# A change to a kernel

A Trainium2 kernel in raw Bass. Each change is traced through the code before it is run; then its result is given, and at the end why.

## The inputs

From the reference program:

~~~python
kernel_name = 'mk_adj_resnorm_d2_adj_r2_271b53'
~~~

The reference program's inputs, by name, type and shape:

~~~text
x: float32 [8, 1024, 128]
adj: float32 [1024, 1024]
L0_gnn_others_weight: float32 [128, 128]
L0_gnn_self_weight: float32 [128, 128]
L0_gnn_att_weight: float32 [256, 1]
L1_gnn_w3_w: float32 [128, 256]
L1_gnn_w3_b: float32 [128]
L1_gnn_u3_w: float32 [128, 128]
L1_gnn_u3_b: float32 [128]
L1_gnn_w4_w: float32 [128, 256]
L1_gnn_w4_b: float32 [128]
L1_gnn_w5_w: float32 [128, 256]
L1_gnn_w5_b: float32 [128]
L1_gnn_u5_w: float32 [128, 128]
L1_gnn_u5_b: float32 [128]
~~~

## The kernel

This version passes the check below. Parts that the changes do not touch are left out, as marked.

~~~python
from contextlib import ExitStack
from concourse import mybir
F32 = mybir.dt.float32
F32R = mybir.dt.float32r
ALU = mybir.AluOpType
ACT = mybir.ActivationFunctionType
AX_X = mybir.AxisListType.X
P = 128
NEG_BIG = -9000000000000000.0
ALPHA = 0.1
EPS = 1e-5
STEPS = 5
def two_layers(nc, x, adj, others_w, self_w, att_w, w3, w3_b, u3, u3_b, w4, w4_b, w5, w5_b, u5, u5_b, out):
    B, N, D = x.shape
    assert D == P and N % (2 * P) == 0 and B % 2 == 0
    NT = N // P
    HT = NT // 2
    H = N // 2
    assert H * 4 == 2048
    PAIRS = B // 2
    with ExitStack() as top:
        def psum(name):
            return top.enter_context(nc.psum_tensor(name, [P, H], F32))
        def sem(name):
            return top.enter_context(nc.semaphore(name))
        def sb(name, shape, dt=F32, ctx=top):
            return ctx.enter_context(nc.sbuf_tensor(name, shape, dt))
        bank = [psum(f"bank{i}") for i in range(8)]
        adjT = sb("adjT", [P, NT, N], F32R)
        x1 = sb("x1", [P, B, NT, D])
        ident = sb("ident", [P, P])
# ... lines 32 to 37 left out
        with ExitStack() as l0:
            def sb0(name, shape, dt=F32):
                return sb(name, shape, dt, l0)
# ... lines 41 to 50 left out
            gates = sb0("gates", [P, 5, D])
            wo = sb0("wo", [P, D])
            ws = sb0("ws", [P, D])
            woT = sb0("woT", [P, D])
            att = sb0("att", [P, 2])
            att_rep = sb0("att_rep", [P, 3, D])
            wa_row = sb0("wa_row", [P, 2 * D])
            wa_rep = sb0("wa_rep", [P, D])
            x_in = sb0("x_in", [P, 2, HT, 2, D])
            c_product = sb0("c_product", [P, HT, 2 * D])
            xT = sb0("xT", [P, 2, N])
            s_row = sb0("s_row", [P, N])
            v_row = sb0("v_row", [P, 2, 2, H])
            c_raw = sb0("c_raw", [P, HT])
            c_lr = sb0("c_lr", [P, HT])
            c_col = sb0("c_col", [P, 2, 2, HT])
# ... lines 67 to 80 left out
            y = sb0("y", [P, 2, NT, D])
            ystat = sb0("ystat", [P, NT, 6])
            ymv = sb0("ymv", [P, 2, NT, 2])
            yc = sb0("yc", [P, NT, D])
            yve = sb0("yve", [P, 2, NT])
            yrs = sb0("yrs", [P, NT])
            bT, bH, bV, bO = bank[0:2], bank[2:4], bank[4:6], bank[6:8]
            turn_bank = (bO[0], bO[1], bH[0], bH[1])
            adj_loaded = [sem(f"adj_loaded_{i}") for i in range(NT)]
            first_loaded = sem("first_loaded")
            ws_loaded = sem("ws_loaded")
            gates_loaded = sem("gates_loaded")
            gates_summed = sem("gates_summed")
            gates_split = sem("gates_split")
            gates_pe = sem("gates_pe")
            x_loaded = [sem("x_loaded_even"), sem("x_loaded_odd")]
            const_ready = sem("const_ready")
            setup_dve = sem("setup_dve")
# ... lines 99 to 102 left out
            degree_step = sem("degree_step")
            mask_ready = sem("mask_ready")
            xT_in_psum = sem("xT_in_psum")
            xT_copied = sem("xT_copied")
            s_in_psum = sem("s_in_psum")
            s_copied = sem("s_copied")
            c_step = sem("c_step")
            c_ready = sem("c_ready")
            v_ready = sem("v_ready")
# ... lines 112 to 116 left out
            prob_used = sem("prob_used")
# ... lines 118 to 122 left out
            glo_ready = sem("glo_ready")
            o_in_psum = sem("o_in_psum")
            yT_ready = sem("yT_ready")
# ... lines 126 to 133 left out
            with nc.Block() as block:
                @block.sync
                def _(sp):
                    sp.dma_start(wo[:], others_w).then_inc(first_loaded, 16)
                    for i in range(2):
                        sp.dma_start(att[:, i:i + 1], att_w[i * D:(i + 1) * D, :]).then_inc(first_loaded, 16)
                    sp.dma_start(x_in[:, 0], x[0].rearrange("(q p a) f -> p q a f", p=P, a=2)).then_inc(x_loaded[0], 16)
                    for q in range(NT):
                        sp.dma_start(adj_in[:, q, :], adj[q * P:(q + 1) * P, :]).then_inc(adj_loaded[q], 16)
                    sp.dma_start(x_in[:, 1], x[1].rearrange("(q p a) f -> p q a f", p=P, a=2)).then_inc(x_loaded[1], 16)
                    sp.dma_start(ws[:], self_w).then_inc(ws_loaded, 16)
                    for i, w in enumerate((w3, w4, w5)):
                        sp.dma_start(w_in[:, i, :], w).then_inc(gates_loaded, 16)
                    for i, w in enumerate((u3, u5)):
                        sp.dma_start(u_in[:, i, :], w).then_inc(gates_loaded, 16)
                    for i, w in enumerate((w3_b, w4_b, w5_b, u3_b, u5_b)):
                        sp.dma_start(bias_in[:, i:i + 1], w.rearrange("(p a) -> p a", a=1)).then_inc(gates_loaded, 16)
                    with sp.Fori(0, PAIRS - 1) as k:
                        for s in range(2):
                            sp.wait_ge(c_step, 4 * k + 2 * s + 1)
                            sp.dma_start(x_in[:, s], x[2 * k + 2 + s].rearrange("(q p a) f -> p q a f", p=P, a=2))\
                              .then_inc(x_loaded[s], 16)
                @block.gpsimd
                def _(pool):
                    pool.memset(ident[:], 0.0).then_inc(const_ready, 1)
                    pool.memset(minus_half[:], -0.5).then_inc(const_ready, 1)
                    pool.memset(att_rep[:], 1.0).then_inc(const_ready, 1)
                    pool.wait_ge(const_ready, 1)
                    pool.affine_select(out=ident[:], in_=ident[:], compare_op=ALU.not_equal, fill=1.0, base=0,
                                       pattern=[[-1, P]], channel_multiplier=1).then_inc(const_ready, 1)
                    def gate_sums():
                        pool.wait_ge(gates_loaded, 16 * 10)
                        left, right = w_in[:, :, 0:D], w_in[:, :, D:2 * D]
                        pool.tensor_copy(gates[:, U3, :], u_in[:, 0, :])
                        pool.tensor_copy(gates[:, U5, :], u_in[:, 1, :])
                        pool.tensor_tensor(gates[:, W34, :], left[:, 0, :], right[:, 0, :], ALU.add)
                        pool.tensor_tensor(gates[:, W4, :], left[:, 1, :], right[:, 1, :], ALU.add)
                        pool.tensor_tensor(gates[:, W5, :], left[:, 2, :], right[:, 2, :], ALU.add).then_inc(gates_summed, 1)
                        pool.wait_ge(gates_summed, 1)
                        pool.tensor_tensor(gates[:, W34, :], gates[:, W34, :], gates[:, W4, :], ALU.subtract)\
                           .then_inc(gates_summed, 1)
                        pool.tensor_tensor(bias[:, 0:2], bias_in[:, 0:2], bias_in[:, 3:4].broadcast_to([P, 2]), ALU.add)
                        pool.tensor_tensor(bias[:, 2:3], bias_in[:, 2:3], bias_in[:, 4:5], ALU.add)
                    def split_g(b):
                        for half in range(2):
                            t = slice(half * HT, half * HT + HT)
                            pool.wait_ge(hs_ready, 2 * b + half + 1)
                            pool.wait_ge(wexp_ready, 2 * b + half + 1)
                            pool.tensor_tensor(g[:, t, :], hs[:, t, :],
                                               wexp[:, t].unsqueeze(2).broadcast_to([P, HT, D]), ALU.mult)\
                                .then_inc(g_ready, 1)
                        for half in range(2):
                            t = slice(half * HT, half * HT + HT)
                            pool.wait_ge(ghi_ready, 2 * b + half + 1)
                            pool.tensor_tensor(g_lo[:, t, :], g[:, t, :], g_hi[:, t, :].bitcast(F32), ALU.subtract)\
                                .then_inc(glo_ready, 1)
                    def norm(b, s):
                        pool.wait_ge(ymv_ready, b + 1)
                        pool.tensor_tensor(yc[:], y[:, s, :, :], ymv[:, s, :, 0:1].broadcast_to([P, NT, D]),
                                           ALU.subtract).then_inc(yc_ready, 1)
                        pool.wait_ge(yve_ready, b + 1)
                        pool.tensor_tensor(yrs[:], yve[:, s, :], minus_half[:], ALU.pow).then_inc(yrs_ready, 1)
                        pool.wait_ge(yrs_ready, b + 1)
                        pool.tensor_tensor(x1[:, b, :, :], yc[:], yrs[:].unsqueeze(2).broadcast_to([P, NT, D]),
                                           ALU.mult).then_inc(x1_ready, 1)
                        pool.wait_ge(x1_ready, b + 1)
                    for k, (dst, at) in enumerate(((hs, 0), (g, 2))):
                        pool.wait_ge(adjT_copied, 4 * k + 4)
                        pool.tensor_tensor(dst[:], adjT[:, :, at * P:(at + 1) * P].bitcast(F32),
                                           adjT[:, :, (at + 1) * P:(at + 2) * P].bitcast(F32), ALU.add)\
                            .then_inc(low_sum_step, 1)
                    pool.wait_ge(low_sum_step, 2)
                    pool.tensor_tensor(g[:], g[:], hs[:], ALU.add).then_inc(low_sum_step, 1)
                    gate_sums()
                    split_g(0)
                    with pool.Fori(0, PAIRS - 1) as k:
                        for s in range(2):
                            split_g(2 * k + s + 1)
                            norm(2 * k + s, s)
                    split_g(B - 1)
                    norm(B - 2, 0)
                @block.scalar
                def _(act):
                    act.sem_inc(y_copied, 2)
                    def copy_x(b, s, first=False):
                        for half in range(2):
                            act.wait_ge(xT_in_psum, 2 * b + half + 1)
                            if not first:
                                act.wait_ge(yT_ready, 2 * b + half - 3)
                            act.activation(xT[:, s, half * H:half * H + H].rearrange("f (q p a) -> f q a p", p=P, a=2),
                                           bT[half][:].rearrange("f (q a p) -> f q a p", p=P, a=2), ACT.Identity)\
                               .then_inc(xT_copied, 1)
                    def copy_adjacency(ns):
                        for n in ns:
                            it, half = n // 2, n % 2
                            act.wait_ge(adj_turned, n + 1)
                            act.activation(adjT[:, half * HT:half * HT + HT, it * P:(it + 1) * P],
                                           turn_bank[n % 4][:].rearrange("p (t i) -> p t i", i=P), ACT.Identity)\
                               .then_inc(adjT_copied, 1)
                    def copy_rows(b):
                        for half in range(2):
                            act.wait_ge(s_in_psum, 2 * b + half + 1)
                            act.activation(s_row[:, half * H:half * H + H], bV[half][:], ACT.Identity)\
                               .then_inc(s_copied, 1)
                    def exponentials(b, first=False):
                        for half in range(2):
                            if not first:
                                act.wait_ge(prob_used, 2 * b + half - 1)
                            for q in range(HT):
                                jt = half * HT + q
                                act.wait_ge(nmx_ready, NT * b + jt + 1)
                                act.activation(prob[:, jt, :], prob[:, jt, :] if first else logit[:, q, :], ACT.Exp, bias=nmx[:, jt:jt + 1],
                                               accum_out=ssum[:, jt:jt + 1]).then_inc(prob_ready, 1)
                            act.wait_ge(dw_ready, 2 * b + half + 1)
                            act.activation(wexp[:, half * HT:half * HT + HT], dw[:, half * HT:half * HT + HT],
                                           ACT.Exp).then_inc(wexp_ready, 1)
                    def round_g(b):
                        for half in range(2):
                            t = slice(half * HT, half * HT + HT)
                            act.wait_ge(g_ready, 2 * b + half + 1)
                            act.activation(g_hi[:, t, :], g[:, t, :], ACT.Identity).then_inc(ghi_ready, 1)
                    def copy_y(b, dst):
                        for half in range(2):
                            act.wait_ge(y_in_psum, 2 * b + half + 1)
                            act.activation(dst[:, half * HT:half * HT + HT, :].rearrange("p t d -> p (t d)"),
                                           bO[half][:], ACT.Identity).then_inc(y_copied, 1)
                    copy_x(0, 0, first=True)
                    copy_adjacency(range(0, 2))
                    copy_rows(0)
                    copy_adjacency(range(2, 2 * NT))
                    copy_x(1, 1, first=True)
                    act.wait_ge(v_ready, 2)
                    copy_rows(1)
                    exponentials(0, first=True)
                    round_g(0)
                    with act.Fori(0, PAIRS - 1) as k:
                        for s in range(2):
                            b = 2 * k + s
                            exponentials(b + 1)
                            copy_x(b + 2, s)
                            copy_y(b, y[:, s, :, :])
                            copy_rows(b + 2)
                            round_g(b + 1)
                    exponentials(B - 1)
                    copy_y(B - 2, y[:, 0, :, :])
                    round_g(B - 1)
                    act.wait_ge(const_ready, 4)
                    act.activation(table_in[:], minus_half[:, 0:1], ACT.Sigmoid)
                    copy_y(B - 1, x1[:, B - 1, :, :])
                @block.vector
                def _(dve):
                    dve.wait_ge(first_loaded, 48)
                    dve.wait_ge(const_ready, 4)
                    dve.tensor_tensor(rs[:, 0:1], att[:, 0:1], att[:, 1:2], ALU.add).then_inc(setup_dve, 1)
                    for i in range(2):
                        dve.tensor_scalar(att_rep[:, i, :], att_rep[:, i, :], att[:, i:i + 1], None, ALU.mult)
                    dve.wait_ge(setup_dve, 1)
                    dve.tensor_scalar(att_rep[:, 2, :], att_rep[:, 2, :], rs[:, 0:1], None, ALU.mult)\
                       .then_inc(setup_dve, 1)
                    dve.wait_ge(setup_pe, 1)
                    dve.tensor_copy(woT[:], bank[4][:, 0:D]).then_inc(setup_dve, 1)
                    dve.wait_ge(setup_pe, 2)
                    dve.tensor_copy(wa_rep[:], bank[7][:, 2 * D:3 * D])
                    dve.tensor_copy(wa_row[:], bank[7][:, 0:2 * D]).then_inc(setup_dve, 1)
                    def gate_parts():
                        dve.wait_ge(gates_pe, 1)
                        dve.tensor_copy(gate_hi[:, 0:4, :].rearrange("p a d -> p (a d)"), bank[5][:]).then_inc(gates_split, 1)
                        dve.tensor_copy(gate_hi[:, 4, :], bank[4][:, 0:D]).then_inc(gates_split, 1)
                        dve.wait_ge(gates_split, 2)
                        dve.tensor_tensor(gate_lo[:, 0:4, :].rearrange("p a d -> p (a d)"), bank[5][:],
                                          gate_hi[:, 0:4, :].rearrange("p a d -> p (a d)").bitcast(F32), ALU.subtract)
                        dve.tensor_tensor(gate_lo[:, 4, :], bank[4][:, 0:D], gate_hi[:, 4, :].bitcast(F32),
                                          ALU.subtract).then_inc(gates_split, 1)
                    def v_rows(b, s):
                        dve.wait_ge(s_copied, 2 * b + 2)
                        for t in range(2):
                            dve.scalar_tensor_tensor(out=v_row[:, s, t, :], in0=s_row[:, t:N:2], scalar=ALPHA,
                                                     in1=s_row[:, t:N:2], op0=ALU.mult, op1=ALU.max)\
                               .then_inc(v_ready, 1)
                    def c_logits(b, s):
                        dve.wait_ge(xT_in_psum, 2 * b + 2)
                        dve.nop(nofuse=True)
                        for q in range(HT):
                            i = dve.tensor_tensor_reduce(c_product[:, q, :], x_in[:, s, q].rearrange("p a f -> p (a f)"),
                                                         wa_row[:], 1.0, 0.0, ALU.mult, ALU.add, c_raw[:, q:q + 1])
                        i.then_inc(c_step, 1)
                        dve.wait_ge(c_step, 2 * b + 1)
                        dve.scalar_tensor_tensor(out=c_lr[:], in0=c_raw[:], scalar=ALPHA, in1=c_raw[:],
                                                 op0=ALU.mult, op1=ALU.max).then_inc(c_step, 1)
                        dve.wait_ge(c_step, 2 * b + 2)
                    def rows(b, s):
                        c_logits(b, s)
                        c_column(b, s)
                        v_rows(b, s)
# ... lines 328 to 330 left out
                    def logits(b, s, half, first=False):
                        def minus_max(q):
                            jt = half * HT + q
                            dve.wait_ge(logit_ready, NT * b + jt + 1)
                            dve.tensor_scalar(nmx[:, jt:jt + 1], mx[:, jt:jt + 1], -1.0, None, ALU.mult)\
                               .then_inc(nmx_ready, 1)
                        for q in range(HT):
                            jt = half * HT + q
                            if q == 0:
                                dve.wait_ge(c_ready, b + 1)
                                dve.wait_ge(v_ready, 2 * b + 2)
                            if not first:
                                dve.wait_ge(prob_ready, NT * b + jt - HT + 1)
                            dve.nop(nofuse=True)
                            dve.tensor_tensor_reduce(prob[:, jt, :] if first else logit[:, q, :], v_row[:, s, half, :], neg[:, jt, :],
                                                     1.0, c_col[:, s, half, q:q + 1], ALU.add, ALU.max,
                                                     mx[:, jt:jt + 1]).then_inc(logit_ready, 1)
                            if q:
                                minus_max(q - 1)
                        minus_max(HT - 1)
                        t = slice(half * HT, half * HT + HT)
                        dve.tensor_tensor(dw[:, t], c_col[:, s, half, :], mx[:, t], ALU.subtract).then_inc(dw_ready, 1)
                    def scale(b):
                        for half in range(2):
                            t = slice(half * HT, half * HT + HT)
                            dve.wait_ge(wexp_ready, 2 * b + half + 1)
                            dve.tensor_tensor(rs[:, t], wexp[:, t], deg[:, t], ALU.mult).then_inc(s_step, 1)
                            dve.wait_ge(s_step, 6 * b + 3 * half + 1)
                            dve.tensor_tensor(rs[:, t], rs[:, t], ssum[:, t], ALU.add).then_inc(s_step, 1)
                            dve.wait_ge(s_step, 6 * b + 3 * half + 2)
                            dve.reciprocal(rs[:, t], rs[:, t]).then_inc(s_step, 1)
                            dve.wait_ge(s_step, 6 * b + 3 * half + 3)
                            dve.wait_ge(h_in_psum, 2 * b + half + 1)
                            dve.tensor_tensor(hs[:, t, :], bH[half][:].rearrange("p (t d) -> p t d", d=D),
                                              rs[:, t].unsqueeze(2).broadcast_to([P, HT, D]), ALU.mult)\
                               .then_inc(hs_ready, 1)
                    def residual(b, s, half):
                        c = slice(half * H, half * H + H)
                        if half == 0:
                            dve.wait_ge(prob_used, 2 * b + 2)
                        else:
                            dve.wait_ge(o_in_psum, b + 1)
                        dve.tensor_tensor(yT[:, c], bO[half][:], xT[:, s, c], ALU.add).then_inc(yT_ready, 1)
                    def moments(b, s):
                        for half in range(2):
                            dve.wait_ge(y_copied, 2 * b + half + 3)
                            for q in range(HT):
                                t = half * HT + q
                                i = dve.bn_stats(ystat[:, t, :], y[:, s, t, :])
                            i.then_inc(ystat_ready, 1)
                        dve.wait_ge(ystat_ready, 2 * b + 2)
                        dve.nop(nofuse=True)
                        for t in range(NT):
                            i = dve.bn_aggr(ymv[:, s, t, :], ystat[:, t, :])
                        i.then_inc(ymv_ready, 1)
                        dve.wait_ge(ymv_ready, b + 1)
                        dve.tensor_scalar(yve[:, s, :], ymv[:, s, :, 1], EPS, None, ALU.add).then_inc(yve_ready, 1)
                    c_logits(0, 0)
                    for n in range(2 * NT):
                        it, half = n // 2, n % 2
                        t = slice(half * HT, half * HT + HT)
# ... lines 392 to 416 left out
                    dve.scalar_tensor_tensor(out=deg[:], in0=empty[:], scalar=float(H), in1=deg[:],
                                             op0=ALU.mult, op1=ALU.max).then_inc(degree_step, 1)
                    dve.wait_ge(degree_step, 7)
                    scale(0)
                    rows(1, 1)
                    gate_parts()
                    for jt in range(NT):
                        dve.tensor_scalar(mask[:, jt, :], adjT[:, jt, H:N].bitcast(F32), 0.0, empty[:, jt:jt + 1],
                                          ALU.is_gt, ALU.max).then_inc(mask_ready, 1)
                    with dve.Fori(0, PAIRS - 1) as k:
                        for s in range(2):
                            b = 2 * k + s
                            logits(b + 1, 1 - s, 0)
                            logits(b + 1, 1 - s, 1)
                            residual(b, s, 0)
                            residual(b, s, 1)
                            scale(b + 1)
                            moments(b, s)
                            rows(b + 2, s)
                    logits(B - 1, 1, 0)
                    logits(B - 1, 1, 1)
                    residual(B - 2, 0, 0)
                    residual(B - 2, 0, 1)
                    scale(B - 1)
                    moments(B - 2, 0)
                    residual(B - 1, 1, 0)
                    residual(B - 1, 1, 1)
                @block.tensor
                def _(pe):
                    pe.wait_ge(const_ready, 4)
# ... lines 447 to 450 left out
                        pe.matmul(bank[7][:, i * D:(i + 1) * D], att_rep[:, i, :], woT[:], start=True, stop=True)
                    pe.matmul(bank[7][:, 2 * D:3 * D], woT[:], att_rep[:, 2, :], start=True, stop=True)\
                      .then_inc(setup_pe, 1)
                    pe.wait_ge(setup_dve, 4)
                    def turn_x(b, s, first=False):
                        pe.wait_ge(x_loaded[s], 8 * (b - s) + 16)
                        if not first:
                            pe.wait_ge(xT_copied, 2 * b)
                        for half in range(2):
                            for q in range(HT):
                                i = pe.transpose(bT[half][:, q * P:(q + 1) * P],
                                                 x_in[:, s, half * (HT // 2) + q // 2, q % 2, :], ident[:])
                            i.then_inc(xT_in_psum, 1)
                    def rows(b, s, first=False):
                        for half in range(2):
                            pe.wait_ge(xT_copied, 2 * b + half + 1)
                            if half == 0 and not first:
                                pe.wait_ge(s_copied, 2 * b)
                            pe.matmul(bV[half][:], wa_rep[:], xT[:, s, half * H:half * H + H], start=True, stop=True)\
                              .then_inc(s_in_psum, 1)
                    def turn_adjacency(ns):
                        for n in ns:
                            it, half = n // 2, n % 2
                            if half == 0:
                                pe.wait_ge(adj_loaded[it], 16)
                            if n >= 4:
                                pe.wait_ge(adjT_copied, n - 3)
                            for q in range(HT):
                                at = (half * HT + q) * P
                                i = pe.transpose(turn_bank[n % 4][:, q * P:(q + 1) * P], adj_in[:, it, at:at + P],
                                                 ident[:])
                            i.then_inc(adj_turned, 1)
                    def project(b, s, first=False):
                        for half in range(2):
                            if not first:
                                pe.wait_ge(hs_ready, 2 * b + half - 1)
                            for q in range(HT):
                                at = (half * HT + q) * P
                                i = pe.matmul(bH[half][:, q * D:(q + 1) * D], xT[:, s, at:at + P], wo[:],
                                              start=True, stop=True)
                            i.then_inc(h_in_psum, 1)
                    def self_product(b, s):
                        pe.wait_ge(y_copied, 2 * b + 2)
                        for half in range(2):
                            pe.matmul(bO[half][:], ws[:], xT[:, s, half * H:half * H + H], start=True, stop=False)
                    def attend(b, s):
                        for jt in range(NT):
                            if jt % HT == 0:
                                pe.wait_ge(hs_ready, 2 * b + jt // HT + 1)
                            i = pe.matmul(bO[0][:], hs[:, jt, :], prob[:, jt, :], start=False, stop=(jt == NT - 1))
                            if jt % HT == HT - 1:
                                i.then_inc(prob_used, 1)
                        for jt in range(NT):
                            if jt % HT == 0:
                                pe.wait_ge(glo_ready, 2 * b + jt // HT + 1)
                                pe.wait_ge(mask_ready, jt + HT)
                            pe.matmul(bO[1][:], g_hi[:, jt, :], mask[:, jt, :], start=False, stop=False)
                            i = pe.matmul(bO[1][:], g_lo[:, jt, :], mask[:, jt, :], start=False, stop=(jt == NT - 1))
                        i.then_inc(o_in_psum, 1)
                    def turn_back(b):
                        for half in range(2):
                            pe.wait_ge(yT_ready, 2 * b + half + 1)
                            for q in range(HT):
                                at = (half * HT + q) * P
                                i = pe.transpose(bO[half][:, q * P:(q + 1) * P], yT[:, at:at + P], ident[:])
                            i.then_inc(y_in_psum, 1)
# ... lines 517 to 520 left out
                    turn_x(1, 1)
                    pe.wait_ge(adjT_copied, 2 * NT)
                    project(0, 0, first=True)
                    rows(1, 1)
                    pe.wait_ge(gates_summed, 2)
                    pe.wait_ge(s_copied, 4)
                    for a in range(4):
                        pe.transpose(bank[5][:, a * D:(a + 1) * D], gates[:, a, :], ident[:])
                    pe.transpose(bank[4][:, 0:D], gates[:, 4, :], ident[:]).then_inc(gates_pe, 1)
                    pe.wait_ge(ws_loaded, 16)
                    self_product(0, 0)
                    with pe.Fori(0, PAIRS - 1) as k:
                        for s in range(2):
                            b = 2 * k + s
# ... lines 535 to 538 left out
                            rows(b + 2, s)
                            self_product(b + 1, 1 - s)
                    project(B - 1, 1)
                    attend(B - 2, 0)
                    turn_back(B - 2)
                    self_product(B - 1, 1)
                    attend(B - 1, 1)
                    turn_back(B - 1)
        A, Bs = 0, 1
        UNITS = range(4)
        with ExitStack() as l1:
            def sb1(name, shape, dt=F32):
                return sb(name, shape, dt, l1)
# ... lines 552 to 575 left out
            def per_unit(name):
                return [sem(f"{name}_{'AB'[u // 2]}{u % 2}") for u in UNITS]
# ... lines 578 to 618 left out
            def count(u, pair):
                return 4 * pair + (2, 3, 0, 1)[u] + 1
            def last_bank(u):
                return (bM if u // 2 == Bs else bC)[u % 2]
            def half_cols(u):
                return slice((u % 2) * H, (u % 2) * H + H)
            def half_tiles(u):
                return slice((u % 2) * HT, (u % 2) * HT + HT)
# ... lines 627 to 638 left out
                def _(sp):
                    def store(pair, units):
                        for u in units:
                            sp.wait_ge(normal, count(u, pair))
                            sp.dma_start(out[2 * pair + u // 2].rearrange("(t p) f -> p t f", p=P)[:, half_tiles(u), :],
                                         y[u][:]).then_inc(stored, 16)
                    sp.sem_inc(y_free, 1)
                    with sp.Fori(0, PAIRS - 1) as pair:
                        store(pair, (2, 3, 0, 1))
                        sp.wait_ge(stored, 4 * 16 * pair + 4 * 16)
                        sp.sem_inc(y_free, 1)
                    store(PAIRS - 1, (2, 3, 0))
                    sp.wait_ge(last_normal, 1)
                    sp.dma_start(out[B - 2].rearrange("(t p) f -> p t f", p=P)[:, HT:NT, :], y[1][:])\
                      .then_inc(stored, 16)
                    sp.wait_ge(stored, 4 * 16 * PAIRS)
# ... lines 655 to 894 left out
                    def residual(u, b, pair):
                        dve.wait_ge(last_turned, count(u, pair))
                        dve.wait_ge(y_free, pair + 1)
                        dve.tensor_tensor(y[u][:], last_bank(u)[:].rearrange("p (t d) -> p t d", d=D),
                                          x1[:, b, half_tiles(u), :], ALU.add).then_inc(y_done, 1)
                    def moments(us, pair):
                        for u in us:
                            dve.wait_ge(y_done, count(u, pair))
                            for q in range(HT):
                                i = dve.bn_stats(ystat[:, u, q, :], y[u][:, q, :])
                            i.then_inc(ystat_done, 1)
                        for u in us:
                            dve.wait_ge(ystat_done, count(u, pair))
                            dve.nop(nofuse=True)
                            for q in range(HT):
                                i = dve.bn_aggr(ymv[:, u, q, :], ystat[:, u, q, :])
                            i.then_inc(ymv_done, 1)
                        for u in us:
                            dve.wait_ge(ymv_done, count(u, pair))
                            dve.tensor_scalar(minus_mean[:, u, :], ymv[:, u, :, 0], -1.0, None, ALU.mult)
                            dve.tensor_scalar(yve[:, u, :], ymv[:, u, :, 1], EPS, None, ALU.add).then_inc(ve_done, 1)
# ... lines 916 to 995 left out
                    def product(dst, gate, hi, lo, first=False, last=False, onto=False, lo_ready=None):
                        pe.matmul(dst, gate_hi[:, gate, :], hi, start=first, stop=False, skip_group_check=onto)
                        pe.matmul(dst, gate_lo[:, gate, :], hi, start=False, stop=False, skip_group_check=onto)
                        if lo_ready:
                            pe.wait_ge(*lo_ready)
                        return pe.matmul(dst, gate_hi[:, gate, :], lo, start=False, stop=last, skip_group_check=onto)
# ... lines 1002 to 1097 left out
_INS = ['x', 'adj', 'L0_gnn_others_weight', 'L0_gnn_self_weight', 'L0_gnn_att_weight', 'L1_gnn_w3_w', 'L1_gnn_w3_b',
        'L1_gnn_u3_w', 'L1_gnn_u3_b', 'L1_gnn_w4_w', 'L1_gnn_w4_b', 'L1_gnn_w5_w', 'L1_gnn_w5_b', 'L1_gnn_u5_w',
        'L1_gnn_u5_b']
def kernel(**inputs):
# ... lines 1102 to 1107 left out
    for name in _INS:
        a = _np.ascontiguousarray(inputs[name])
        arrays[f"in_{name}_dram"] = a
        args.append(nc.dram_tensor(f"in_{name}_dram", a.shape, _mybir.dt.from_np(a.dtype), kind="ExternalInput").ap())
    out = nc.dram_tensor("out_0_dram", inputs["x"].shape, _mybir.dt.float32, kind="ExternalOutput").ap()
# ... lines 1113 to 1116 left out
~~~

## The check

Each version is built for the chip and then run in the instruction-level simulator with its race detector on. The run must end, and the outputs must be finite and agree with the reference within bounds. A version can fail by a data race, a semaphore race, a deadlock, NaN or inf, wrong values, a read of memory that it has not written, or a refusal by the build. The simulator fills memory that was never written with NaN and refuses most reads of bytes that still belong to an earlier tile. The race detector takes semaphore waits and drains, with what follows from them, as order. Queue order serves between TensorE's matmuls and transposes, except in the row-tile case below; on another engine it does not order a compute instruction's write after an earlier compute instruction's read, whatever the distance. It also counts as data races, when nothing orders them, two engines on one PSUM bank and 32-partition quadrant, reads included; two matmuls from different row tiles of one tiling mode into one bank and quadrant; and two Pool instructions in which different Q7 cores both read or both write the same 16 partitions, the cores being counted from each operand's start partition. A wait on an engine's compute instruction covers its earlier compute instructions. Most reads of SBUF or PSUM bytes last written under another tensor's name are refused, padding included.

## Change 1, to the kernel above

~~~diff
--- before.py
+++ after.py
@@ -51,15 +51,21 @@
             gates = sb0("gates", [P, 5, D])
             wo = sb0("wo", [P, D])
             ws = sb0("ws", [P, D])
-            woT = sb0("woT", [P, D])
+            woT = gates[:, 0, :]
             att = sb0("att", [P, 2])
-            att_rep = sb0("att_rep", [P, 3, D])
+            att_rep = gates[:, 1:4, :]
             wa_row = sb0("wa_row", [P, 2 * D])
-            wa_rep = sb0("wa_rep", [P, D])
             x_in = sb0("x_in", [P, 2, HT, 2, D])
             c_product = sb0("c_product", [P, HT, 2 * D])
-            xT = sb0("xT", [P, 2, N])
             s_row = sb0("s_row", [P, N])
+            xT_hi = sb0("xT_hi", [P, 2, N], F32R)
+            xT_lo = sb0("xT_lo", [P, 2, N], F32R)
+            wo_hi = sb0("wo_hi", [P, D], F32R)
+            wo_lo = sb0("wo_lo", [P, D], F32R)
+            wa_hi = sb0("wa_hi", [P, D], F32R)
+            wa_lo = sb0("wa_lo", [P, D], F32R)
+            ws_hi = sb0("ws_hi", [P, D], F32R)
+            ws_lo = sb0("ws_lo", [P, D], F32R)
             v_row = sb0("v_row", [P, 2, 2, H])
             c_raw = sb0("c_raw", [P, HT])
             c_lr = sb0("c_lr", [P, HT])
@@ -81,10 +87,13 @@
             y = sb0("y", [P, 2, NT, D])
             ystat = sb0("ystat", [P, NT, 6])
             ymv = sb0("ymv", [P, 2, NT, 2])
-            yc = sb0("yc", [P, NT, D])
             yve = sb0("yve", [P, 2, NT])
             yrs = sb0("yrs", [P, NT])
             bT, bH, bV, bO = bank[0:2], bank[2:4], bank[4:6], bank[6:8]
+            def turned(half):
+                return bT[half][:].rearrange("f (q a p) -> f q a p", p=P, a=2)
+            def interleaved(ap):
+                return ap.rearrange("f (q p a) -> f q a p", p=P, a=2)
             turn_bank = (bO[0], bO[1], bH[0], bH[1])
             adj_loaded = [sem(f"adj_loaded_{i}") for i in range(NT)]
             first_loaded = sem("first_loaded")
@@ -103,9 +112,11 @@
             degree_step = sem("degree_step")
             mask_ready = sem("mask_ready")
             xT_in_psum = sem("xT_in_psum")
-            xT_copied = sem("xT_copied")
+            s_copied = sem("s_copied")
+            xT_rounded = sem("xT_rounded")
+            xT_split = sem("xT_split")
+            ws_step = sem("ws_step")
             s_in_psum = sem("s_in_psum")
-            s_copied = sem("s_copied")
             c_step = sem("c_step")
             c_ready = sem("c_ready")
             v_ready = sem("v_ready")
@@ -189,12 +200,12 @@
                                 .then_inc(glo_ready, 1)
                     def norm(b, s):
                         pool.wait_ge(ymv_ready, b + 1)
-                        pool.tensor_tensor(yc[:], y[:, s, :, :], ymv[:, s, :, 0:1].broadcast_to([P, NT, D]),
+                        pool.tensor_tensor(y[:, s, :, :], y[:, s, :, :], ymv[:, s, :, 0:1].broadcast_to([P, NT, D]),
                                            ALU.subtract).then_inc(yc_ready, 1)
                         pool.wait_ge(yve_ready, b + 1)
                         pool.tensor_tensor(yrs[:], yve[:, s, :], minus_half[:], ALU.pow).then_inc(yrs_ready, 1)
                         pool.wait_ge(yrs_ready, b + 1)
-                        pool.tensor_tensor(x1[:, b, :, :], yc[:], yrs[:].unsqueeze(2).broadcast_to([P, NT, D]),
+                        pool.tensor_tensor(x1[:, b, :, :], y[:, s, :, :], yrs[:].unsqueeze(2).broadcast_to([P, NT, D]),
                                            ALU.mult).then_inc(x1_ready, 1)
                         pool.wait_ge(x1_ready, b + 1)
                     for k, (dst, at) in enumerate(((hs, 0), (g, 2))):
@@ -204,6 +215,12 @@
                             .then_inc(low_sum_step, 1)
                     pool.wait_ge(low_sum_step, 2)
                     pool.tensor_tensor(g[:], g[:], hs[:], ALU.add).then_inc(low_sum_step, 1)
+                    pool.wait_ge(ws_loaded, 16)
+                    pool.tensor_tensor(ws[:], ws[:], ident[:], ALU.add).then_inc(ws_step, 1)
+                    pool.wait_ge(ws_step, 1)
+                    pool.tensor_scalar(ws_hi[:], ws[:], 1.0, 1.0, ALU.mult, ALU.mult).then_inc(ws_step, 1)
+                    pool.wait_ge(ws_step, 2)
+                    pool.tensor_tensor(ws_lo[:], ws[:], ws_hi[:].bitcast(F32), ALU.subtract).then_inc(ws_step, 1)
                     gate_sums()
                     split_g(0)
                     with pool.Fori(0, PAIRS - 1) as k:
@@ -215,14 +232,11 @@
                 @block.scalar
                 def _(act):
                     act.sem_inc(y_copied, 2)
-                    def copy_x(b, s, first=False):
+                    def round_x(b, s):
                         for half in range(2):
                             act.wait_ge(xT_in_psum, 2 * b + half + 1)
-                            if not first:
-                                act.wait_ge(yT_ready, 2 * b + half - 3)
-                            act.activation(xT[:, s, half * H:half * H + H].rearrange("f (q p a) -> f q a p", p=P, a=2),
-                                           bT[half][:].rearrange("f (q a p) -> f q a p", p=P, a=2), ACT.Identity)\
-                               .then_inc(xT_copied, 1)
+                            act.activation(interleaved(xT_hi[:, s, half * H:half * H + H]), turned(half), ACT.Identity)\
+                               .then_inc(xT_rounded, 1)
                     def copy_adjacency(ns):
                         for n in ns:
                             it, half = n // 2, n % 2
@@ -230,11 +244,20 @@
                             act.activation(adjT[:, half * HT:half * HT + HT, it * P:(it + 1) * P],
                                            turn_bank[n % 4][:].rearrange("p (t i) -> p t i", i=P), ACT.Identity)\
                                .then_inc(adjT_copied, 1)
-                    def copy_rows(b):
+                    def copy_rows(b, first=False):
+                        if not first:
+                            act.wait_ge(v_ready, 2 * b)
                         for half in range(2):
                             act.wait_ge(s_in_psum, 2 * b + half + 1)
                             act.activation(s_row[:, half * H:half * H + H], bV[half][:], ACT.Identity)\
                                .then_inc(s_copied, 1)
+                    def copy_yT(b):
+                        for half in range(2):
+                            if half == 0:
+                                act.wait_ge(prob_used, 2 * b + 2)
+                            else:
+                                act.wait_ge(o_in_psum, b + 1)
+                            act.activation(yT[:, half * H:half * H + H], bO[half][:], ACT.Identity).then_inc(yT_ready, 1)
                     def exponentials(b, first=False):
                         for half in range(2):
                             if not first:
@@ -257,28 +280,30 @@
                             act.wait_ge(y_in_psum, 2 * b + half + 1)
                             act.activation(dst[:, half * HT:half * HT + HT, :].rearrange("p t d -> p (t d)"),
                                            bO[half][:], ACT.Identity).then_inc(y_copied, 1)
-                    copy_x(0, 0, first=True)
+                    round_x(0, 0)
                     copy_adjacency(range(0, 2))
-                    copy_rows(0)
+                    copy_rows(0, first=True)
                     copy_adjacency(range(2, 2 * NT))
-                    copy_x(1, 1, first=True)
-                    act.wait_ge(v_ready, 2)
+                    round_x(1, 1)
+                    exponentials(0, first=True)
                     copy_rows(1)
-                    exponentials(0, first=True)
                     round_g(0)
                     with act.Fori(0, PAIRS - 1) as k:
                         for s in range(2):
                             b = 2 * k + s
                             exponentials(b + 1)
-                            copy_x(b + 2, s)
+                            copy_yT(b)
+                            round_x(b + 2, s)
                             copy_y(b, y[:, s, :, :])
                             copy_rows(b + 2)
                             round_g(b + 1)
                     exponentials(B - 1)
+                    copy_yT(B - 2)
                     copy_y(B - 2, y[:, 0, :, :])
                     round_g(B - 1)
                     act.wait_ge(const_ready, 4)
                     act.activation(table_in[:], minus_half[:, 0:1], ACT.Sigmoid)
+                    copy_yT(B - 1)
                     copy_y(B - 1, x1[:, B - 1, :, :])
                 @block.vector
                 def _(dve):
@@ -292,9 +317,14 @@
                        .then_inc(setup_dve, 1)
                     dve.wait_ge(setup_pe, 1)
                     dve.tensor_copy(woT[:], bank[4][:, 0:D]).then_inc(setup_dve, 1)
+                    dve.tensor_copy(wo_hi[:], wo[:]).then_inc(setup_dve, 1)
                     dve.wait_ge(setup_pe, 2)
-                    dve.tensor_copy(wa_rep[:], bank[7][:, 2 * D:3 * D])
+                    dve.tensor_copy(wa_hi[:], bank[7][:, 2 * D:3 * D]).then_inc(setup_dve, 1)
                     dve.tensor_copy(wa_row[:], bank[7][:, 0:2 * D]).then_inc(setup_dve, 1)
+                    dve.wait_ge(setup_dve, 5)
+                    dve.tensor_tensor(wo_lo[:], wo[:], wo_hi[:].bitcast(F32), ALU.subtract)
+                    dve.tensor_tensor(wa_lo[:], bank[7][:, 2 * D:3 * D], wa_hi[:].bitcast(F32), ALU.subtract)\
+                       .then_inc(setup_dve, 1)
                     def gate_parts():
                         dve.wait_ge(gates_pe, 1)
                         dve.tensor_copy(gate_hi[:, 0:4, :].rearrange("p a d -> p (a d)"), bank[5][:]).then_inc(gates_split, 1)
@@ -304,6 +334,12 @@
                                           gate_hi[:, 0:4, :].rearrange("p a d -> p (a d)").bitcast(F32), ALU.subtract)
                         dve.tensor_tensor(gate_lo[:, 4, :], bank[4][:, 0:D], gate_hi[:, 4, :].bitcast(F32),
                                           ALU.subtract).then_inc(gates_split, 1)
+                    def rest_of_x(b, s):
+                        for half in range(2):
+                            dve.wait_ge(xT_rounded, 2 * b + half + 1)
+                            dve.tensor_tensor(interleaved(xT_lo[:, s, half * H:half * H + H]), turned(half),
+                                              interleaved(xT_hi[:, s, half * H:half * H + H].bitcast(F32)),
+                                              ALU.subtract).then_inc(xT_split, 1)
                     def v_rows(b, s):
                         dve.wait_ge(s_copied, 2 * b + 2)
                         for t in range(2):
@@ -364,13 +400,6 @@
                             dve.tensor_tensor(hs[:, t, :], bH[half][:].rearrange("p (t d) -> p t d", d=D),
                                               rs[:, t].unsqueeze(2).broadcast_to([P, HT, D]), ALU.mult)\
                                .then_inc(hs_ready, 1)
-                    def residual(b, s, half):
-                        c = slice(half * H, half * H + H)
-                        if half == 0:
-                            dve.wait_ge(prob_used, 2 * b + 2)
-                        else:
-                            dve.wait_ge(o_in_psum, b + 1)
-                        dve.tensor_tensor(yT[:, c], bO[half][:], xT[:, s, c], ALU.add).then_inc(yT_ready, 1)
                     def moments(b, s):
                         for half in range(2):
                             dve.wait_ge(y_copied, 2 * b + half + 3)
@@ -385,6 +414,7 @@
                         i.then_inc(ymv_ready, 1)
                         dve.wait_ge(ymv_ready, b + 1)
                         dve.tensor_scalar(yve[:, s, :], ymv[:, s, :, 1], EPS, None, ALU.add).then_inc(yve_ready, 1)
+                    rest_of_x(0, 0)
                     c_logits(0, 0)
                     for n in range(2 * NT):
                         it, half = n // 2, n % 2
@@ -417,9 +447,9 @@
                     dve.scalar_tensor_tensor(out=deg[:], in0=empty[:], scalar=float(H), in1=deg[:],
                                              op0=ALU.mult, op1=ALU.max).then_inc(degree_step, 1)
                     dve.wait_ge(degree_step, 7)
+                    rest_of_x(1, 1)
                     scale(0)
                     rows(1, 1)
-                    gate_parts()
                     for jt in range(NT):
                         dve.tensor_scalar(mask[:, jt, :], adjT[:, jt, H:N].bitcast(F32), 0.0, empty[:, jt:jt + 1],
                                           ALU.is_gt, ALU.max).then_inc(mask_ready, 1)
@@ -428,19 +458,15 @@
                             b = 2 * k + s
                             logits(b + 1, 1 - s, 0)
                             logits(b + 1, 1 - s, 1)
-                            residual(b, s, 0)
-                            residual(b, s, 1)
                             scale(b + 1)
+                            rest_of_x(b + 2, s)
                             moments(b, s)
                             rows(b + 2, s)
                     logits(B - 1, 1, 0)
                     logits(B - 1, 1, 1)
-                    residual(B - 2, 0, 0)
-                    residual(B - 2, 0, 1)
                     scale(B - 1)
+                    gate_parts()
                     moments(B - 2, 0)
-                    residual(B - 1, 1, 0)
-                    residual(B - 1, 1, 1)
                 @block.tensor
                 def _(pe):
                     pe.wait_ge(const_ready, 4)
@@ -451,23 +477,28 @@
                         pe.matmul(bank[7][:, i * D:(i + 1) * D], att_rep[:, i, :], woT[:], start=True, stop=True)
                     pe.matmul(bank[7][:, 2 * D:3 * D], woT[:], att_rep[:, 2, :], start=True, stop=True)\
                       .then_inc(setup_pe, 1)
-                    pe.wait_ge(setup_dve, 4)
+                    pe.wait_ge(setup_dve, 6)
                     def turn_x(b, s, first=False):
                         pe.wait_ge(x_loaded[s], 8 * (b - s) + 16)
                         if not first:
-                            pe.wait_ge(xT_copied, 2 * b)
+                            pe.wait_ge(xT_split, 2 * b)
                         for half in range(2):
                             for q in range(HT):
                                 i = pe.transpose(bT[half][:, q * P:(q + 1) * P],
                                                  x_in[:, s, half * (HT // 2) + q // 2, q % 2, :], ident[:])
                             i.then_inc(xT_in_psum, 1)
+                    def product(dst, w_hi, w_lo, b, s, half, stop):
+                        c = slice(half * H, half * H + H)
+                        pe.wait_ge(xT_rounded, 2 * b + half + 1)
+                        pe.matmul(dst, w_hi[:], xT_hi[:, s, c], start=True, stop=False)
+                        pe.matmul(dst, w_lo[:], xT_hi[:, s, c], start=False, stop=False)
+                        pe.wait_ge(xT_split, 2 * b + half + 1)
+                        return pe.matmul(dst, w_hi[:], xT_lo[:, s, c], start=False, stop=stop)
                     def rows(b, s, first=False):
                         for half in range(2):
-                            pe.wait_ge(xT_copied, 2 * b + half + 1)
                             if half == 0 and not first:
                                 pe.wait_ge(s_copied, 2 * b)
-                            pe.matmul(bV[half][:], wa_rep[:], xT[:, s, half * H:half * H + H], start=True, stop=True)\
-                              .then_inc(s_in_psum, 1)
+                            product(bV[half][:], wa_hi, wa_lo, b, s, half, True).then_inc(s_in_psum, 1)
                     def turn_adjacency(ns):
                         for n in ns:
                             it, half = n // 2, n % 2
@@ -486,13 +517,15 @@
                                 pe.wait_ge(hs_ready, 2 * b + half - 1)
                             for q in range(HT):
                                 at = (half * HT + q) * P
-                                i = pe.matmul(bH[half][:, q * D:(q + 1) * D], xT[:, s, at:at + P], wo[:],
-                                              start=True, stop=True)
+                                dst = bH[half][:, q * D:(q + 1) * D]
+                                pe.matmul(dst, xT_hi[:, s, at:at + P], wo_hi[:], start=True, stop=False)
+                                pe.matmul(dst, xT_hi[:, s, at:at + P], wo_lo[:], start=False, stop=False)
+                                i = pe.matmul(dst, xT_lo[:, s, at:at + P], wo_hi[:], start=False, stop=True)
                             i.then_inc(h_in_psum, 1)
                     def self_product(b, s):
                         pe.wait_ge(y_copied, 2 * b + 2)
                         for half in range(2):
-                            pe.matmul(bO[half][:], ws[:], xT[:, s, half * H:half * H + H], start=True, stop=False)
+                            product(bO[half][:], ws_hi, ws_lo, b, s, half, False)
                     def attend(b, s):
                         for jt in range(NT):
                             if jt % HT == 0:
@@ -521,14 +554,9 @@
                     turn_x(1, 1)
                     pe.wait_ge(adjT_copied, 2 * NT)
                     project(0, 0, first=True)
+                    pe.wait_ge(ws_step, 3)
+                    self_product(0, 0)
                     rows(1, 1)
-                    pe.wait_ge(gates_summed, 2)
-                    pe.wait_ge(s_copied, 4)
-                    for a in range(4):
-                        pe.transpose(bank[5][:, a * D:(a + 1) * D], gates[:, a, :], ident[:])
-                    pe.transpose(bank[4][:, 0:D], gates[:, 4, :], ident[:]).then_inc(gates_pe, 1)
-                    pe.wait_ge(ws_loaded, 16)
-                    self_product(0, 0)
                     with pe.Fori(0, PAIRS - 1) as k:
                         for s in range(2):
                             b = 2 * k + s
@@ -539,6 +567,11 @@
                             rows(b + 2, s)
                             self_product(b + 1, 1 - s)
                     project(B - 1, 1)
+                    pe.wait_ge(gates_summed, 2)
+                    pe.wait_ge(s_copied, 2 * B)
+                    for a in range(4):
+                        pe.transpose(bank[5][:, a * D:(a + 1) * D], gates[:, a, :], ident[:])
+                    pe.transpose(bank[4][:, 0:D], gates[:, 4, :], ident[:]).then_inc(gates_pe, 1)
                     attend(B - 2, 0)
                     turn_back(B - 2)
                     self_product(B - 1, 1)
~~~

### Trace

1. Hunks in order.
 - Allocation: `woT` and `att_rep` become views of `gates`. `wa_rep`, `xT` and `yc` go. F32R pairs for x, wo, wa and ws come in.
 - Helpers `turned` and `interleaved` are added.
 - Semaphores: `xT_copied` goes; `xT_rounded`, `xT_split` and `ws_step` come.
 - Pool: `norm` works in place in `y`, and ws gets identity added and is split.
 - ACT: `round_x` and `copy_yT` are new, `copy_rows` gains a `v_ready` wait, and `exponentials(0)` moves before `copy_rows(1)`.
 - DVE: set-up adds `wo_hi`, `wa_hi`, `wo_lo`, `wa_lo`; `rest_of_x` is new; `residual` goes; `gate_parts` moves to the tail.
 - PE: set-up wait 4 becomes 6; three-term products are used; gate transposes move to the tail.

2. The aliases. `woT` holds columns 0 of `gates` and `att_rep` columns 1 to 3. Pool's `gate_sums` rewrites them. Could that overtake the PE set-up matmuls? Pool first does `pool.wait_ge(adjT_copied, 4 * k + 4)`. ACT's copies wait on `adj_turned`, incremented by PE transposes issued after the set-up matmuls. A wait on a PE instruction covers its earlier ones, so this is ordered. The tensor name is the same throughout, and the gate transposes wait on `gates_summed` 2.

3. `setup_dve`, counted by hand on the vector queue.
 - `rs[:, 0:1]` gives 1.
 - `att_rep[:, 2, :]` gives 2.
 - `woT` gives 3.
 - `wo_hi` gives 4.
 - After `setup_pe` 2, `wa_hi` gives 5.
 - `wa_row` gives 6.
 - Then `dve.wait_ge(setup_dve, 5)`, then `wo_lo` without an increment, then `wa_lo` with one, giving 7.
 The wait for 5 does cover both high parts that the subtractions read. The old chain ended at 4 on `wa_row`, and PE waited for exactly 4. The new chain ends at 7.

4. Question: is `pe.wait_ge(setup_dve, 6)` enough? Value 6 is reached when `wa_row` completes. That covers `wa_row` and all before it, but neither `wo_lo` nor `wa_lo`. Both instructions of the tail, `wo_lo[:], wo[:], wo_hi...` and `wa_lo[:], bank[7][:, 2 * D:3 * D]...`, can still be in flight when PE proceeds.

5. What PE does after that wait. `turn_x(0, 0)` waits only on `x_loaded` and writes bank 0 and 1. ACT's `round_x(0, 0)` waits only on `xT_in_psum`, so `xT_rounded` carries no order from DVE beyond value 6. In `rows(0, 0)`, `product` waits `xT_rounded` 1, issues the `w_hi` matmul, then `pe.matmul(dst, w_lo[:], xT_hi[:, s, c], ...)`. That reads `wa_lo`. Only afterwards comes `pe.wait_ge(xT_split, ...)`, the first wait whose increment lies behind `wa_lo` in the DVE queue. So the first read of `wa_lo` has no order after its write: a read/write race in SBUF, and possibly a read of unwritten bytes.

6. The same gap in PSUM. `turn_bank[1]` is `bO[1]`, which is bank 7. For n = 1, `turn_adjacency` waits nothing beyond the adjacency load, since `n >= 4` is false, and its four transposes write all 512 columns of bank 7. DVE's `wa_lo` subtraction reads columns 256 to 383 of bank 7 on all quadrants. The order depends on where the first `turn_adjacency` stands relative to `rows(0, 0)` in left-out lines 517 to 520. ACT calls `copy_adjacency(range(0, 2))` before `copy_rows(0)`, which suggests the transposes come first, before any `xT_split` wait. The Trainium skill's PSUM page says that two engines on one bank and quadrant at once collide, so this is a second unordered pair. An explicit wait inside the left-out lines cannot be excluded by sight, but the diff does not change them, and no earlier count of `setup_dve` could have been 7.

7. `wo_lo` itself: `project(0, 0)` comes after `rows(0, 0)`, whose third matmul waits on `xT_split`. The DVE increment for that is behind `wo_lo`, so this read is ordered.

8. Reuse of the x halves. ACT's `round_x(b + 2, s)` overwrites `xT_hi[:, s]`. Just before, `copy_yT(b)` waits `o_in_psum` b + 1, which is behind `self_product(b)` and `project(b)` on PE. `rest_of_x(b + 2, s)` waits `xT_rounded`, which inherits that. The bT banks are released through `pe.wait_ge(xT_split, 2 * b)`, after both the ACT and DVE reads.

9. In-place `y`. `copy_y(b)` on ACT follows `round_g(b)` with `g_ready` 2b + 2, which Pool increments after `norm(b - 2)` and its `x1_ready` wait. The overwrite is ordered. DVE's reads by `bn_stats` end before `ymv_ready`, which `norm` awaits.

10. `s_row`: `copy_rows(b)` now awaits `v_ready` 2b, so v_rows(b - 1) has read it. For b = 1 that is 2, the old explicit wait. `exponentials(0)` needs logits and `dw`, not rows 1, so no cycle appears. `yT` is rewritten after `copy_y(b - 1)` has waited for the transposes that read it.

11. Tail: `gate_parts` follows `scale(B - 1)`, whose h comes from `project(B - 1, 1)`; PE transposes into banks 4 and 5 come after `s_copied` 2B. No cycle in printed lines.

12. Legality and space. F32R operands pair with F32R in the products; each DVE subtraction has one PSUM input; Pool's new instructions touch only SBUF. With N = 1024 the removed buffers are 14,848 bytes and the added ones 19,456, a net 4,608 per partition; the total cannot be formed here.

13. Weighing. The missing seventh count is met at the very start of the kernel and is unordered on every schedule as far as the printed waits go: PE's read of `wa_lo`, and very likely bank 7 as well. Stale or NaN values could follow from it, but the detector should report the unordered access first. The forecast is a data race.

Verdict before the run: it fails with a data race (chance of passing: 4 in 100).

### Result

The version failed with a data race.

~~~text
PsumBankConflict: PSUM bank conflict (core 0): PE WRITE(bank7) and the earlier DVE READ(bank7) both use PSUM bank 7, partitions 0-31, and nothing orders them: the earlier instruction is DVE instruction #10 and engine PE is only synchronized with DVE instructions through #8.
Prior Instruction I-538 : DVE TensorTensor out=[dt.float32r@wa_lo_set:[[128, 128], [1, 128]]] in=[dt.float32@bank7_set+256:[[512, 128], [1, 128]], dt.float32@wa_hi_set:[[128, 128], [1, 128]]] op=AluOpType.subtract  update:S[setup_dve]++1
Current Instruction I-1126 :  PE Matmult out=[dt.float32@bank7_set:[[512, 128], [1, 128]]] in=[dt.float32@ident_set:[[128, 128], [1, 128]], dt.float32@x1_set+512:[[8192, 128], [1, 128]]] start_tensor_calc=True stop_tensor_calc=True is_transpose=True tile_size=(128, 128) tile_position=(0, 0) 
~~~

## Trying a fix

Steps 3, 4 and 6 found it. DVE #10 (I-538) is the `wa_lo` subtraction, count 7; #8 is `wa_row`, count 6, where `pe.wait_ge(setup_dve, 6)` stops. I-1126 is a transpose into `bank7`. PE must await 7, which also covers step 5's `wa_lo` read.

~~~diff
--- before.py
+++ after.py
@@ -478,5 +478,5 @@
                     pe.matmul(bank[7][:, 2 * D:3 * D], woT[:], att_rep[:, 2, :], start=True, stop=True)\
                       .then_inc(setup_pe, 1)
-                    pe.wait_ge(setup_dve, 6)
+                    pe.wait_ge(setup_dve, 7)
                     def turn_x(b, s, first=False):
                         pe.wait_ge(x_loaded[s], 8 * (b - s) + 16)
~~~

Count 7 comes from `wa_lo` and covers `wo_lo`, so every later PE write of bank 7 and read of the low parts is ordered. DVE needs only `setup_pe` 2 to reach it, which PE signals before this wait, so no cycle arises. The printed waits that replace `residual` still order `hs`, `yT`, `xT_hi` and the output banks. The remaining risk is a hidden fault in left-out lines, or in the moved gate work. Chance of passing: 87 in 100.

The patched version failed with a data race.

~~~text
RaceCondition: Single-core race (core 0)
WRITE(g) without proper synchronization with prior op READ(g) which is Pool instruction #26, but this WRITE is only synchronized with Pool instructions through #25.
Prior Instruction I-145 :  PL TensorTensor wait:S[ghi_ready]>=1 out=[dt.float32r@g_lo_set:[[1024, 128], [1, 512]]] in=[dt.float32@g_set:[[1024, 128], [1, 512]], dt.float32@g_hi_set:[[1024, 128], [1, 512]]] op=AluOpType.subtract  update:S[glo_ready]++1
Current Instruction I-163 :  PL TensorTensor wait:S[wexp_ready]>=R[Pool_tmp_159] out=[dt.float32@g_set:[[1024, 128], [1, 512]]] in=[dt.float32@hs_set:[[1024, 128], [1, 512]], dt.float32@wexp_set:[[8, 128], [1, 4], [0, 128]]] op=AluOpType.mult  update:S[g_ready]++1
~~~

### A second try, on top of the first

The run shows that the first fault is gone and a second one, which it hid, now shows. Pool I-145, #26, is `split_g(0)`'s first `g_lo` subtraction and reads the first half of `g`. I-163 is `split_g(1)`'s first product and writes that half. Its `wexp_ready` wait follows `round_g(0)`, which awaited `g_ready` 2, hence #25 and no further. Before change 1, its `hs_ready` 3 also came after `residual(0, 0, 1)`, which awaited `o_in_psum` 1, and `attend` signals that behind `glo_ready` 2. Removing `residual` from DVE before `scale` cut this chain. Pool's queue does not order a compute instruction's write after an earlier compute instruction's read. The product of batch b and a given half needs `glo_ready` 2b + half - 1: 1 and 2 for batch 1. A wait in `split_g` supplies exactly that for both halves.

~~~diff
--- before.py
+++ after.py
@@ -186,9 +186,11 @@
                         pool.tensor_tensor(bias[:, 0:2], bias_in[:, 0:2], bias_in[:, 3:4].broadcast_to([P, 2]), ALU.add)
                         pool.tensor_tensor(bias[:, 2:3], bias_in[:, 2:3], bias_in[:, 4:5], ALU.add)
-                    def split_g(b):
+                    def split_g(b, first=False):
                         for half in range(2):
                             t = slice(half * HT, half * HT + HT)
                             pool.wait_ge(hs_ready, 2 * b + half + 1)
                             pool.wait_ge(wexp_ready, 2 * b + half + 1)
+                            if not first:
+                                pool.wait_ge(glo_ready, 2 * b + half - 1)
                             pool.tensor_tensor(g[:, t, :], hs[:, t, :],
                                                wexp[:, t].unsqueeze(2).broadcast_to([P, HT, D]), ALU.mult)\
@@ -223,5 +225,5 @@
                     pool.tensor_tensor(ws_lo[:], ws[:], ws_hi[:].bitcast(F32), ALU.subtract).then_inc(ws_step, 1)
                     gate_sums()
-                    split_g(0)
+                    split_g(0, first=True)
                     with pool.Fori(0, PAIRS - 1) as k:
                         for s in range(2):
~~~

Each overwrite of a half of `g` now follows the subtraction that read it. The awaited increments belong to Pool instructions already issued, so no cycle arises, and the first batch skips the wait. Other orders once lent by `residual` hold by printed waits: `hs` and `rs` through `prob_used` and `wexp_ready`, `g_hi` and `g_lo` through `copy_yT`. Risk remains in the left-out lines, the moved gate work and the tail. Chance of passing: 86 in 100.

The patched version passed the check.

The run confirms both waits together: 7 orders PE behind `wa_lo`, and `glo_ready` orders each overwrite of `g`. Both faults are cured for the check; the patched version was not run on a chip. The new wait gives up Q7 cores starting the next product before others finish the subtraction. All operands of the pair start at partition 0, and a core starts the next instruction only after it has finished its share of the one before, so each core already reads its part of `g` before it overwrites it. On a chip this second wait may therefore do no more than state an order that the check does not take from the Pool queue; the wait for 7 orders a pair that the chip leaves open too. An `o_in_psum` wait in DVE's `scale` would also order it, but would restore the hold that the change removed with `residual`.

## Why change 1 failed

The deciding rule for the first fault goes by bank and quadrant, as the check and the Trainium skill's PSUM page say, so disjoint columns do not help. The old kernel had no `wa_lo`: its last read of bank 7, in `wa_row`, gave count 4, and PE waited for 4.

The second fault goes by the check's other rule: outside TensorE, queue order does not order a compute instruction's write after an earlier compute instruction's read, whatever the distance. `residual` had supplied that order for `g` as a by-product of its wait for PE. The waits for `g_ready` and `ghi_ready` cover the making and rounding of `g`, not the subtraction that reads it last.

On a chip nothing orders the pair on bank 7 either. The PSUM page says a collision raises an error and spoils the colliding read, here the source of `wa_lo`. PE may also read `wa_lo` before it is written. Whether they meet in time was not run.

The trace in hindsight. Steps 3, 4 and 6 decided the first fault and hold. Step 13 ranked the `wa_lo` read first and bank 7 as "very likely"; the detector named bank 7, and the `wa_lo` gap, not named by it, is closed by the same wait for 7 in the patched version. The trace did not find the second fault: steps 8 to 10 follow the reuse of x, `y`, `s_row` and `yT`, but not of `g`, after `residual` goes. One false remark, step 12: "each DVE subtraction has one PSUM input"; `wo_lo` subtracts `wo_hi` from `wo`, both in SBUF, so it has 0. Steps 6 and 7 leaned on the left-out order of `turn_adjacency`, `rows(0, 0)` and `project(0, 0)`.

To carry over. When a set-up chain gains instructions after the one whose count another engine awaits, recount the semaphore to the last instruction that touches a PSUM bank that engine uses next, writes an operand it reads next or reads or writes a buffer it writes next, and compare that count with the wait, unless another chain gives the order. When a change removes an instruction that waits, list every later read or write that leaned on its wait, those on other engines included.
